# A change to a kernel

A Trainium2 kernel in raw Bass. Each change is traced through the code before it is run; then its result is given, and at the end why.

## The inputs

From the reference program:

~~~python
kernel_name = 'mk_xattn_ffn_d2_seqx_r8_b44a02'
~~~

The reference program's inputs, by name, type and shape:

~~~text
x: float32 [64, 64, 128]
ctx_1024: float32 [64, 64, 128]
mask_1x1xSxS2_ik0: int32 [1, 1, 64, 64]
mask_BxSxS2_ik1: int32 [64, 64, 64]
L0_xattn_w_q: float32 [128, 128]
L0_xattn_w_k: float32 [128, 128]
L0_xattn_w_v: float32 [128, 128]
L0_xattn_w_o: float32 [128, 128]
L0_ffn_w_router: float32 [8, 128]
L0_ffn_w1: float32 [128, 2048]
L0_ffn_w2: float32 [2048, 128]
L1_xattn_wq_kernel: float32 [128, 128]
L1_xattn_wq_bias: float32 [128]
L1_xattn_wk_kernel: float32 [128, 128]
L1_xattn_wk_bias: float32 [128]
L1_xattn_wv_kernel: float32 [128, 128]
L1_xattn_wv_bias: float32 [128]
L1_xattn_wo_kernel: float32 [128, 128]
L1_xattn_wo_bias: float32 [128]
L1_ffn_router_w: float32 [8, 128]
L1_ffn_w1: float32 [8, 128, 512]
L1_ffn_w2: float32 [8, 512, 128]
~~~

## The kernel

This version passes the check below. Parts that the changes do not touch are left out, as marked.

~~~python
import numpy as np
import concourse.bass as bass
from concourse import mybir
from contextlib import ExitStack
F32, F16, BF16 = mybir.dt.float32, mybir.dt.float16, mybir.dt.bfloat16
I32, U32 = mybir.dt.int32, mybir.dt.uint32
ALU, ACT, AX = mybir.AluOpType, mybir.ActivationFunctionType, mybir.AxisListType
B, S, D, H = 64, 64, 128, 16
HD = D // H
P = 128
T = B * S
NT = T // P
SB = 4
ST_TOK = SB * S
STEPS = B // SB
PAIRS = SB // 2
G = 4
HPG = H // G
HP = H // 2
STACK = 4
E = 8
FF = (256, 512)
FT = tuple(f // P for f in FF)
SLOT_TILES = 72
FU = 8
ROW = D + 2
CAP = T + P
SPARE_TILE = E * CAP
YROWS = 2 * T
LN_UP = 512.0
W_UP = 2.0 ** 13
DOWN = 2.0 ** -21
MASKED = -(2.0 ** 60)
class Signal:
    def __init__(self, sem, per):
        self.sem, self.per = sem, per
    def after(self, n, k=None):
        return n * self.per + (self.per if k is None else k)
def build(nc, a, out):
    ctx = ExitStack()
    with ctx:
        def sb(name, shape, dt=F32):
            return ctx.enter_context(nc.sbuf_tensor(name, shape, dt))
        def ps(name):
            return ctx.enter_context(nc.psum_tensor(name, [P, 512], F32))
        def sem(name):
            return ctx.enter_context(nc.semaphore(name))
        def signal(name, per=1):
            return Signal(sem(name), per)
        slots_dram = [nc.dram_tensor(f"slots{l}", [SPARE_TILE + P, ROW], F32, kind="Internal").ap() for l in range(2)]
        y_dram = [nc.dram_tensor(f"experts_out{l}", [YROWS, D], F32, kind="Internal").ap() for l in range(2)]
# ... lines 52 to 59 left out
        headmask = cst[:, P:P + 4]
# ... lines 61 to 63 left out
        spare = cst[:, P + 4 + E + SLOT_TILES:P + 4 + E + SLOT_TILES + 2]
# ... lines 65 to 70 left out
        stage = sb("stage", [P, 4096])
# ... lines 72 to 79 left out
        NCOL = 19
# ... lines 81 to 104 left out
        kq = [sb(f"kq{p}", [P, G, 2 * ST_TOK], F16) for p in range(2)]
        pick = sb("pick", [P, 4, G, STACK, 32], F16)
        kbd = [sb(f"kbd{p}", [P, G, SB, HPG, S], F16) for p in range(2)]
# ... lines 108 to 115 left out
        p_f = sb("p_f", [P, HP, ST_TOK])
# ... lines 117 to 139 left out
        ra = stage[:, 0:256].rearrange("p (t e) -> p t e", e=E)
        rb = stage[:, 256:512].rearrange("p (t e) -> p t e", e=E)
        rsm = stage[:, 1280:1280 + 8 * NT].rearrange("p (k t) -> p k t", t=NT)
        gate = sb("gate", [P, 2, NT])
        cnt = sb("cnt", [P, 8, E])
        cnt_i = sb("cnt_i", [P, E], I32)
        tcmp, tadd = (stage[:, c:c + SLOT_TILES * E].rearrange("p (i e) -> p i e", e=E) for c in (2304, 2304 + SLOT_TILES * E))
        texp = sb("texp", [P, SLOT_TILES])
        texp_i = sb("texp_i", [P, SLOT_TILES], I32)
        first = sb("first", [P, SLOT_TILES])
        first_i = sb("first_i", [P, SLOT_TILES], I32)
        run_i = sb("run_i", [P, E], I32)
        xs = [sb(f"xs{p}", [P, ROW]) for p in range(FU)]
# ... lines 153 to 155 left out
        h_hi = [p_hi[:, 2 * p:2 * p + 2, :].rearrange("p h t -> p (h t)") for p in range(2)]
        h_lo = [p_lo[:, 2 * p:2 * p + 2, :].rearrange("p h t -> p (h t)") for p in range(2)]
        ys = [p_f[:, 4 + p // 2, (p % 2) * D:(p % 2 + 1) * D] for p in range(FU)]
        dst = sb("dst", [P, FU], U32)
        YT, YB = 4, 3
        yb = [stage[:, p * 2 * YT * D:(p + 1) * 2 * YT * D].rearrange("p (t k d) -> p t k d", k=2, d=D) for p in range(YB)]
        fill = stage[:, 4096 - ROW:]
        W01 = ctx.enter_context(nc.psum_tensor("W01", [P, 1024], F32))
        W = [W01[:, 0:512], W01[:, 512:1024], ps("W2"), ps("W3")]
        SC = [ps(f"SC{i}") for i in range(2)]
        SCT = [ps(f"SCT{i}") for i in range(2)]
        ld = {k: sem("ld_" + k) for k in ("ctx", "x", "cst", "attn", "bias", "m0", "m1")}
        N_FFW = 5
        ld_ffw = [sem(f"ld_ffw{i}") for i in range(N_FFW)]
        pre_dve = sem("pre_dve")
        pre_act = sem("pre_act")
# ... lines 172 to 179 left out
        xt_lo = signal("xt_lo")
        kq_mm = signal("kq_mm")
        kq_hi = signal("kq_hi")
        kq_lo = signal("kq_lo")
        sk_mm = signal("sk_mm", G)
        sk_ev = signal("sk_ev", G)
        kb_v = signal("kb_v", 3 * G)
        kb_a = signal("kb_a", G)
        cdup = signal("cdup", 2)
        v_mm = signal("v_mm")
        vh = signal("vh", 2)
        vl = signal("vl", 2)
        s_mm = signal("s_mm", 4)
        mx = signal("mx", 4)
# ... lines 194 to 209 left out
        chosen = signal("chosen", 3)
# ... lines 211 to 220 left out
        rr_dve = sem("rr_dve")
# ... lines 222 to 242 left out
        NCH = NT // YT
        CTX, WQ, WK, WV, WO, WR, W1, W2 = 0, (1, 8), (2, 9), (3, 10), (4, 11), (5, 12), (6, 13), (7, 14)
        BQ, BK, BV, BO = 15, 16, 17, 18
        ESC, KAPV, OSC, RSC, GSC, HS, YSC, BKS, BQS, BOS = range(10)
        class Chain:
            def __init__(self, eng, sm):
                self.eng, self.sem, self.n = eng, sm, 0
            def __call__(self, ins):
                ins.then_inc(self.sem, 1)
                self.n += 1
                return self.n
            def wait(self, n=None):
                self.eng.wait_ge(self.sem, self.n if n is None else n)
        mark = {}
        def wait_step(eng, sig, l, j, k=None):
            if isinstance(j, int):
                j = min(j, STEPS - 1)
                if l * STEPS + j < 0:
                    return
            eng.wait_ge(sig.sem, sig.after(l * STEPS + j, k))
        def apart(eng):
            eng.sem_inc(passed, 1)
        def steps(eng, body, between=None):
            for i in range(6):
                body(i, i % 2)
                if between:
                    between(i)
            with eng.Fori(6, STEPS - 3, 2) as i:
                body(i, 0)
                body(i + 1, 1)
            for i in range(STEPS - 2, STEPS + 5):
                body(i, i % 2)
                if between:
                    between(i)
        def in_range(j):
            return not isinstance(j, int) or 0 <= j < STEPS
# ... lines 279 to 281 left out
        def prologue_sync(sp):
# ... lines 283 to 287 left out
            sp.dma_start(x[:, :, :], a["x"].rearrange("(t p) d -> p t d", p=P)).then_inc(ld["x"], 16)
            sp.dma_start(stage[:, 0:2048], w_dram[0, "w1"]).then_inc(ld_ffw[0], 16)
            sp.dma_start(stage[:, 2048:4096].rearrange("p (k d) -> p k d", d=D), w_dram[0, "w2"]).then_inc(ld_ffw[1], 16)
            sp.wait_ge(pre_pe, NT // 4)
            sp.dma_start(stage2.rearrange("p (e h) -> p e h", e=E), w_dram[1, "w1"]).then_inc(ld_ffw[2], 16)
            sp.wait_ge(pre_dve, mark["ffw_lo", 1])
            sp.dma_start(stage[:, :].rearrange("p (k d) -> p k d", d=D), w_dram[1, "w2"]).then_inc(ld_ffw[3], 16)
            sp.wait_ge(pre_dve, mark["ffw_lo", 2])
            sp.dma_start(mask1, a["mask1"].rearrange("(t p) k -> p t k", p=P)).then_inc(ld["m1"], 16)
            sp.wait_ge(pre_dve, mark["fill"])
            for l in range(2):
                sp.dma_start(slots_dram[l][SPARE_TILE:SPARE_TILE + P, :], fill).then_inc(filled, 16)
        def prologue_act_loads(act):
            act.dma_start(cst[:, :], a["const_f32"]).then_inc(ld["cst"], 16)
            act.dma_start(cst_f, a["const_tables"]).then_inc(ld["cst"], 16)
            for i, k in enumerate(("bq", "bk", "bv", "bo")):
                act.dma_start(bias_col[:, i:i + 1], a[k].rearrange("(p a) -> p a", a=1)).then_inc(ld["bias"], 16)
                for r in range(3):
                    act.dma_start(bias_row[r:r + 1, i, :], a[k].rearrange("(a n) -> a n", a=1)).then_inc(ld["bias"], 16)
            for b in range(2):
                act.dma_start(mask0[b * S:(b + 1) * S, :], a["mask0"]).then_inc(ld["m0"], 16)
        def amax_of(c, col, src):
            return c(nc.vector.tensor_reduce(amax[:, col:col + 1], src, AX.XY if len(src.shape) > 2 else AX.X, ALU.max,
                                             apply_absolute_value=True))
        def scales(c, cols):
# ... lines 313 to 317 left out
            if lo == CTX:
                c(nc.vector.tensor_tensor(pw[:, WQ[1]:WO[1] + 1], pw[:, WQ[1]:WO[1] + 1], pw[:, BQ:BO + 1], ALU.max))
                c.wait()
            c(nc.vector.reciprocal(scl[:, lo:hi], pw[:, lo:hi]))
            c.wait()
            c(nc.vector.tensor_scalar(scl[:, lo:hi], scl[:, lo:hi], W_UP, None, ALU.mult))
            c.wait()
        ATTN_W = [(w, l, n + 4 * l, c) for l in range(2) for n, (w, c) in enumerate(((wq, WQ), (wk, WK), (wv, WV), (wo, WO)))]
        FFW = [(w1, 0, W1, stage[:, 0:2048]), (w2, 0, W2, stage[:, 2048:4096]), (w1, 1, W1, stage2), (w2, 1, W2, stage[:, :])]
        HI_DONE = NT // 4 + 8 + 2 + 1
        def dst_src(w, l, s, n):
            src = attn_f[:, n, :]
            return w[l][s][:, :], src
        def prologue_dve(dve):
# ... lines 332 to 338 left out
            mark["zeroed"] = c.n
            c.wait()
            for p in range(2):
                for h2 in range(2):
# ... lines 343 to 372 left out
            for l in range(2):
                dve.wait_ge(pre_act, NT // 4 + 8 + l + 1)
                c(nc.vector.scalar_tensor_tensor(out=wr[l][1][:, :], in0=rt_f[:, l, :], scalar=scl[:, WR[l]:WR[l] + 1],
                                                 in1=wr[l][0][:, :], op0=ALU.mult, op1=ALU.subtract))
            c.wait()
            eye = ident.rearrange("p (g x) -> p g x", g=G)
            for b_, blocks in enumerate(((0, 1), (2,), (0, 2), (1,))):
                for k in blocks:
                    c(nc.vector.tensor_copy(pick[:, b_, :, k, :], eye))
            for l in range(2):
                def col(k, l=l):
                    return der[:, l, k:k + 1]
                def product(k, xs_, f, l=l):
                    c(nc.vector.tensor_tensor(col(k), xs_[0], xs_[1], ALU.mult))
                    c.wait()
                    for y in xs_[2:]:
                        c(nc.vector.tensor_tensor(col(k), col(k), y, ALU.mult))
                        c.wait()
                    c(nc.vector.tensor_scalar(col(k), col(k), f, None, ALU.mult))
                    c.wait()
                pc = {k: pw[:, v:v + 1] for k, v in (("c", CTX), ("q", WQ[l]), ("k", WK[l]), ("v", WV[l]), ("o", WO[l]), ("r", WR[l]))}
                sc_ = {k: scl[:, v:v + 1] for k, v in (("c", CTX), ("q", WQ[l]), ("k", WK[l]), ("v", WV[l]), ("o", WO[l]))}
# ... lines 395 to 403 left out
            for n, (i, k) in enumerate(((0, BQS), (1, BKS), (3, BOS))):
                dstb, t3 = bias3[:, n, :], brow_t[:, i, :]
                part = brow_parts[0][:, i, :]
                c(nc.vector.tensor_scalar(part, bias_row[:, i, :], der[0:3, 1, k:k + 1], None, ALU.mult))
                c.wait()
                for r in range(3):
                    c(nc.vector.tensor_copy(dstb, part))
                    c.wait()
                    if r == 0:
                        c(nc.vector.tensor_scalar(t3, dstb, ident[0:3, 0:1], None, ALU.mult))
                    else:
                        c(nc.vector.scalar_tensor_tensor(out=t3, in0=dstb, scalar=ident[0:3, r:r + 1], in1=t3,
                                                         op0=ALU.mult, op1=ALU.add))
                    c.wait()
                    if r < 2:
                        nxt = brow_parts[r + 1][:, i, :]
                        c(nc.vector.tensor_tensor(nxt, part, dstb, ALU.subtract))
                        c.wait()
                        part = nxt
                c(nc.vector.tensor_copy(dstb, t3))
            dve.wait_ge(ld["m0"], 32)
            c(nc.vector.tensor_scalar(biasn0[:, :], mask0[:, :], 0.0, MASKED, ALU.is_equal, ALU.mult))
            mark["biasn0"] = c.n
            c.wait()
            mark["attn_ready"] = c.n
            mark["pre_dve"] = c.n
            c.wait()
            return c
        def between_dve(dve, c, i):
            if i == 0:
                for n in range(2):
                    w, l, col, src = FFW[n]
                    dve.wait_ge(ld_ffw[n], 16)
                    amax_of(c, col[l], src)
                mark["ffw_amax", 0] = c.n
            if i in (STEPS - 2, STEPS - 1):
                n = 2 + i - (STEPS - 2)
                w, l, col, src = FFW[n]
                dve.wait_ge(ld_ffw[n], 16)
                amax_of(c, col[l], src)
                mark["ffw_amax", 1] = c.n
            if i in (1, STEPS):
                l = int(i == STEPS)
                dve.wait_ge(pre_pool, 3 + l)
                scales(c, (W1[l], W2[l] + 1))
                mark["ffw_scale", l] = c.n
                p1, p2 = pw[:, W1[l]:W1[l] + 1], pw[:, W2[l]:W2[l] + 1]
                c(nc.vector.tensor_scalar(der[:, l, GSC:GSC + 1], p1, 1.0 / (LN_UP * W_UP), None, ALU.mult))
                c(nc.vector.tensor_scalar(der[:, l, HS:HS + 1], scl[:, W1[l]:W1[l] + 1], 2.0 ** -7, None, ALU.mult))
                c(nc.vector.tensor_tensor(der[:, l, YSC:YSC + 1], p1, p2, ALU.mult))
                c.wait()
                c(nc.vector.tensor_scalar(der[:, l, YSC:YSC + 1], der[:, l, YSC:YSC + 1], 2.0 ** 7 / W_UP ** 2, None, ALU.mult))
            if i in (2, 3, STEPS + 1, STEPS + 2):
                n = {2: 0, 3: 1, STEPS + 1: 2, STEPS + 2: 3}[i]
                w, l, col, src = FFW[n]
                dve.wait_ge(pre_act, HI_DONE + n + 1)
                c(nc.vector.scalar_tensor_tensor(out=w[l][1][:, :], in0=src, scalar=scl[:, col[l]:col[l] + 1],
                                                 in1=w[l][0][:, :], op0=ALU.mult, op1=ALU.subtract))
                mark["ffw_lo", n] = c.n
            if i == STEPS + 2:
                c.wait()
                c(nc.vector.memset(fill, 0.0))
                c.wait()
                c(nc.vector.tensor_copy(fill[:, D:ROW], spare))
                mark["fill"] = c.n
                c.wait()
        def between_pool(pool, i):
            if i in (0, STEPS - 1):
                l = int(i > 0)
                pool.wait_ge(pre_dve, mark["ffw_amax", l])
                cols = slice(W1[l], W2[l] + 1)
                nc.gpsimd.partition_all_reduce(amax[:, cols], amax[:, cols], P, bass.bass_isa.ReduceOp.absmax).then_inc(pre_pool, 1)
        def between_act(act, i):
            n = {2: 0, 3: 1, STEPS + 1: 2, STEPS + 2: 3}.get(i)
            if n is not None:
                w, l, col, src = FFW[n]
                act.wait_ge(pre_dve, mark["ffw_scale", l])
                nc.scalar.activation(w[l][0][:, :], src, ACT.Copy, scale=scl[:, col[l]:col[l] + 1]).then_inc(pre_act, 1)
        def mask1_dve(dve, c):
            dve.wait_ge(ld["m1"], 16)
            c(nc.vector.tensor_scalar(biasn1[:, :, :], mask1.rearrange("p (t k) -> p t k", k=S), 0.0, MASKED, ALU.is_equal, ALU.mult))
            mark["biasn1"] = c.n
        def mask1_pe(pe):
            pe.wait_ge(pre_dve, mark["biasn1"])
            for u in range(NT // 8):
                if u >= 2:
                    pe.wait_ge(pre_act, HI_DONE + 4 + u - 1)
                for t in range(8):
                    last = nc.tensor.transpose(W[2 + u % 2][0:S, t * S:(t + 1) * S].bitcast(BF16), biasn1[:, 8 * u + t, :], ident_b)
                last.then_inc(pre_pe, 1)
            pe.wait_ge(pre_act, HI_DONE + 4 + NT // 8)
        def mask1_act(act):
            for u in range(NT // 8):
                act.wait_ge(pre_pe, NT // 4 + 2 + u)
                nc.scalar.activation(biast1[:, u * 1024:(u + 1) * 1024], W[2 + u % 2][0:S, :].bitcast(BF16), ACT.Copy).then_inc(pre_act, 1)
        def prologue_pool(pool):
            absmax = bass.bass_isa.ReduceOp.absmax
            pool.wait_ge(pre_dve, mark["amax"])
            nc.gpsimd.partition_all_reduce(amax[:, :], amax[:, :], P, absmax).then_inc(pre_pool, 1)
        def prologue_act(act):
# ... lines 504 to 515 left out
            mark["pre_act"] = c.n
            c.wait()
        def prologue_pe(pe):
            pe.wait_ge(ld["ctx"], 16)
# ... lines 520 to 530 left out
        def tok(j):
            return j * ST_TOK, j * PAIRS
        LOGITS = slice(ST_TOK, ST_TOK + PAIRS * E)
        RANKS = slice(LOGITS.stop, LOGITS.stop + (PAIRS + 1) * E)
        def attn_pe(pe, l):
            def scores(j, p, u):
                hf_, pair = u // 2, u % 2
                bank = SC[pair]
                if u >= 2:
                    wait_step(pe, mx, l, j, u - 1)
                else:
                    wait_step(pe, mx, l, j - 1, u + 3)
                wait_step(pe, kb_v, l, j, 6 * (hf_ + 1))
                wait_step(pe, kb_a, l, j, 2 * (hf_ + 1))
                msk = biasn0[:, :] if l == 0 else biasn1[:, j * PAIRS + pair, :]
                nc.tensor.matmul(bank[:, :].rearrange("p (h k) -> p h k", k=S), ident_b,
                                 msk.unsqueeze(1).to_broadcast([P, 8, S]), start=True, stop=True)
                for gl in range(2):
                    g = 2 * hf_ + gl
                    for b2 in range(2):
# ... lines 551 to 598 left out
            def transposes(bank, src, sig, n=2):
                for t in range(n):
                    last = nc.tensor.transpose(bank[:, t * P:(t + 1) * P], src(t), ident)
                last.then_inc(sig.sem, 1)
            def proj(out_, pairs_):
                for k, (lhs, rhs) in enumerate(pairs_):
                    last = nc.tensor.matmul(out_, lhs, rhs, start=(k == 0), stop=(k == len(pairs_) - 1))
                return last
            ones3 = ones_b[0:3, :].unsqueeze(1).to_broadcast([3, 2, P])
            def keys_queries(j):
                c_hi, c_lo = ctx_hi[:, bass.ds(j * ST_TOK, ST_TOK)], ctx_lo[:, bass.ds(j * ST_TOK, ST_TOK)]
                for w, o0, r_hi_, r_lo_, bi in ((wk, 0, c_hi, c_lo, 1), (wq, ST_TOK, x_hi[:, :], x_lo[:, :], 0)):
                    w_hi, w_lo = w[l][0][:, :], w[l][1][:, :]
                    last = proj(W[2][:, o0:o0 + ST_TOK], [(w_hi, r_hi_), (w_hi, r_lo_), (w_lo, r_hi_)])
                    if l == 1:
                        last = nc.tensor.matmul(W[2][:, o0:o0 + ST_TOK].rearrange("p (a b) -> p a b", a=2),
                                                bias3[:, bi, :], ones3, start=False, stop=True, skip_group_check=True)
                last.then_inc(kq_mm.sem, 1)
            def stack(j, g):
                if g == 0:
                    wait_step(pe, kq_lo, l, j)
                if g >= 2:
                    wait_step(pe, sk_ev, l, j, g - 1)
                elif g == 1:
                    wait_step(pe, xr, l, j - 3)
                    wait_step(pe, top, l, j - 4)
                    wait_step(pe, ranked, l, j - 5, 2)
                for w in range(2):
                    o_ = W[2 + g % 2][:, w * ST_TOK:(w + 1) * ST_TOK]
                    last = proj(o_, [(pick[:, 2 * w + s_, g].rearrange("p k x -> p (k x)"), nat[:, s_, w * ST_TOK:(w + 1) * ST_TOK])
                                     for s_ in range(2)])
                last.then_inc(sk_mm.sem, 1)
            def body(i, p):
# ... lines 632 to 670 left out
                if in_range(i + 1):
                    wait_step(pe, ln1, l, i + 1)
                    wait_step(pe, sk_ev, l, i, 3)
                    transposes(W[2], lambda t: xn[:, t, :], xt_mm)
                if in_range(i):
                    scores(i, p, 0)
                    scores(i, p, 1)
                if in_range(i):
                    wait_step(pe, sk_ev, l, i)
                else:
                    wait_step(pe, xr, l, i - 3)
# ... lines 682 to 717 left out
        def attn_act(act, l):
            def exponentials(j, g):
                wait_step(act, st_mm, l, j, g + 1)
                if g == 0:
                    wait_step(act, pv_mm, l, j - 1)
                wait_step(act, pl, l, j - 1, g + 1)
                src = SCT[g % 2][:, :].rearrange("p (h q) -> p h q", h=2)
                nc.scalar.activation(p_f[:, 2 * g:2 * g + 2, :], src, ACT.Exp, scale=der[:, l, ESC:ESC + 1]).then_inc(ex.sem, 1)
                nc.scalar.activation(p_hi[:, 2 * g:2 * g + 2, :], src, ACT.Exp, scale=der[:, l, ESC:ESC + 1]).then_inc(ex.sem, 1)
            def stack(j, p, g):
                wait_step(act, sk_mm, l, j, g + 1)
                if g == 0:
                    wait_step(act, st_mm, l, j - 2)
                nc.scalar.activation(kq[p][:, g, :], W[2 + g % 2][:, :], ACT.Copy).then_inc(sk_ev.sem, 1)
            def last_head(j, p, g):
                wait_step(act, sk_ev, l, j, g + 1)
                nc.scalar.activation(kbd[p][:, g, :, 3, :], kq[p][:, g, 0:ST_TOK].rearrange("p (b k) -> p b k", k=S), ACT.Copy,
                                     scale=headmask[:, 3:4]).then_inc(kb_a.sem, 1)
            def context_twice(j):
                wait_step(act, v_mm, l, j - 1)
                for cd, c_ in ((cd_hi, ctx_hi), (cd_lo, ctx_lo)):
                    src = c_[:, bass.ds(j * ST_TOK, ST_TOK)].rearrange("p (b k) -> p b k", k=S)
                    nc.scalar.activation(cd[:, :, :, :], src.unsqueeze(2).to_broadcast([P, SB, 2, S]), ACT.Copy).then_inc(cdup.sem, 1)
            def keys_queries(j):
                wait_step(act, kq_mm, l, j)
                wait_step(act, sk_mm, l, j - 1)
                nc.scalar.activation(nat[:, 0, :], W[2][:, :], ACT.Copy, scale=DOWN).then_inc(kq_hi.sem, 1)
            def x_halves(j):
                wait_step(act, xt_mm, l, j)
                wait_step(act, kq_mm, l, j - 1)
                nc.scalar.activation(x_hi[:, :], W[2][:, 0:ST_TOK], ACT.Copy, scale=LN_UP).then_inc(xt_hi.sem, 1)
            def body(i, p):
                if in_range(i - 1):
                    wait_step(act, nt_mm, l, i - 1)
                    wait_step(act, st_mm, l, i - 2)
                    nc.scalar.activation(nmt[:, :], W[0][0:3 * H, 0:P].bitcast(BF16), ACT.Copy).then_inc(nt_ev.sem, 1)
                if in_range(i):
                    context_twice(i)
                if in_range(i - 1):
                    exponentials(i - 1, 0)
                if in_range(i):
                    stack(i, p, 0)
                    stack(i, p, 1)
                    last_head(i, p, 0)
                    last_head(i, p, 1)
                if in_range(i - 2):
                    wait_step(act, ot_mm, l, i - 2)
                    wait_step(act, oo_mm, l, i - 3)
                    nc.scalar.activation(o_hi[:, :], W[0][:, 0:ST_TOK], ACT.Identity, bias=bv_col[:, l:l + 1]).then_inc(ot_hi.sem, 1)
                if in_range(i - 1):
                    exponentials(i - 1, 1)
                if in_range(i - 3):
                    wait_step(act, rt_mm, l, i - 3)
                    wait_step(act, lg_mm, l, i - 4)
                    nc.scalar.activation(r_hi[:, :], W[1][:, 0:ST_TOK], ACT.Copy, scale=LN_UP).then_inc(rt_hi.sem, 1)
                if in_range(i):
                    stack(i, p, 2)
                    stack(i, p, 3)
                    last_head(i, p, 2)
                    last_head(i, p, 3)
                if in_range(i - 1):
                    exponentials(i - 1, 2)
                if in_range(i + 1):
                    x_halves(i + 1)
                if in_range(i):
                    wait_step(act, v_mm, l, i)
# ... lines 784 to 796 left out
        def attn_dve(dve, l, pre):
            def stats(sig, which, src, l_, j):
                apart(dve)
                for t in range(2):
                    nc.vector.bn_stats(stat[:, which, t, :], src(t)).then_inc(sig.sem, 1)
                for t in range(2):
                    dve.wait_ge(sig.sem, sig.after(l * STEPS + j, t + 1))
                    apart(dve)
                    nc.vector.bn_aggr(mv[:, which, t, :], stat[:, which, t, :]).then_inc(sig.sem, 1)
                dve.wait_ge(sig.sem, sig.after(l * STEPS + j, 4))
                nc.vector.tensor_scalar(ve[:, which, :], mv[:, which, :, 1], 1e-5, None, ALU.add).then_inc(sig.sem, 1)
            def norm(sig, rsig, which, src, dst_, l_, j):
                wait_step(dve, rsig, l, j)
                for t in range(2):
                    nc.vector.tensor_scalar(dst_(t), src(t), mv[:, which, t, 0:1], rs[:, which, t:t + 1],
                                            ALU.subtract, ALU.mult).then_inc(sig.sem, 1)
            def ln1_stats(j):
                stats(ln1, 0, lambda t: x[:, j * PAIRS + t, :], l, j)
            def ln1_norm(j):
                wait_step(dve, xt_mm, l, j - 1)
                norm(ln1, rs1, 0, lambda t: x[:, j * PAIRS + t, :], lambda t: xn[:, t, :], l, j)
            def lo_of(out_, in0, s_, in1, sig, op0=ALU.mult):
                nc.vector.scalar_tensor_tensor(out=out_, in0=in0, scalar=s_, in1=in1, op0=op0, op1=ALU.subtract).then_inc(sig.sem, 1)
            def x_halves(j):
                wait_step(dve, xt_hi, l, j)
                lo_of(x_lo[:, :], W[2][:, 0:ST_TOK], LN_UP, x_hi[:, :], xt_lo)
            def largest(j, u):
                wait_step(dve, s_mm, l, j, u + 1)
                nc.vector.tensor_reduce(nmax[:, u % 2, 8 * (u // 2):8 * (u // 2) + 8],
                                        SC[u % 2][:, :].rearrange("p (h k) -> p h k", k=S), AX.X, ALU.max,
                                        negate=True).then_inc(mx.sem, 1)
            def heads_apart(j, p, g):
                wait_step(dve, sk_ev, l, j, g + 1)
                for h in range(3):
                    nc.vector.tensor_scalar(kbd[p][:, g, :, h, :], kq[p][:, g, 0:ST_TOK].rearrange("p (b k) -> p b k", k=S), headmask[:, h:h + 1], None,
                                            ALU.mult).then_inc(kb_v.sem, 1)
            def sums(j):
                wait_step(dve, pv_mm, l, j)
                for b2 in range(2):
                    nc.vector.reciprocal(rden[rows_of[b2], :, :], num[b2][:, :, :, HD]).then_inc(pvn.sem, 1)
            def outputs(j, b2):
                if b2 == 0:
                    wait_step(dve, ot_mm, l, j - 1)
                wait_step(dve, pvn, l, j, b2 + 1)
                nc.vector.tensor_tensor(o[rows_of[b2], :, :].rearrange("p r (h c) -> p r h c", c=HD), num[b2][:, :, :, 0:HD],
                                        rden[rows_of[b2], :, :].unsqueeze(3).to_broadcast([S, PAIRS, H, HD]), ALU.mult).then_inc(pvn.sem, 1)
# ... lines 843 to 846 left out
            def keys_queries(j):
                wait_step(dve, kq_hi, l, j)
                lo_of(nat[:, 1, :], W[2][:, :], DOWN, nat[:, 0, :], kq_lo)
            def body(i, p):
# ... lines 851 to 853 left out
                    wait_step(dve, kept, l, j - 1)
                    norm(ln2, rs2, 1, lambda t: x[:, j * PAIRS + t, :], lambda t: xn2[:, t, :], l, j)
                if in_range(i + 1):
                    ln1_stats(i + 1)
                if in_range(i):
                    heads_apart(i, p, 0)
                    heads_apart(i, p, 1)
                if in_range(i - 2):
                    wait_step(dve, ot_hi, l, i - 2)
                    lo_of(o_lo[:, :], W[0][:, 0:ST_TOK], bv_col[:, l:l + 1], o_hi[:, :], ot_lo, ALU.add)
                if in_range(i - 4):
                    wait_step(dve, chosen, l, i - 4)
                    wait_step(dve, rank_mm, l, i - 5)
                    nc.vector.tensor_tensor(onehot[:, :, :, :].rearrange("p t k e -> p (t k) e"),
                                            iota8.unsqueeze(1).to_broadcast([P, 2 * PAIRS, E]),
                                            chosen_f[:, :, :].rearrange("p t k -> p (t k)").unsqueeze(2).to_broadcast([P, 2 * PAIRS, E]),
                                            ALU.is_equal).then_inc(hot.sem, 1)
                if in_range(i + 1):
                    ln1_norm(i + 1)
                if in_range(i):
                    heads_apart(i, p, 2)
                    heads_apart(i, p, 3)
                    largest(i, 0)
                if in_range(i - 3):
                    wait_step(dve, rt_hi, l, i - 3)
                    lo_of(r_lo[:, :], W[1][:, 0:ST_TOK], LN_UP, r_hi[:, :], rt_lo)
                if in_range(i):
                    largest(i, 1)
# ... lines 882 to 952 left out
            if l:
                wait_step(dve, ranked, 0, STEPS - 1)
                dve.wait_ge(rr_dve, mark["route_texp", 0])
            nc.vector.tensor_copy(run[:, :], base8).then_inc(run_set, 1)
# ... lines 957 to 967 left out
            def power(which, lsig, rsig, j):
                wait_step(pool, lsig, l, j, 5)
                nc.gpsimd.tensor_tensor(rs[:, which, :], ve[:, which, :], half[:, :], ALU.pow).then_inc(rsig.sem, 1)
# ... lines 971 to 973 left out
                def send(t):
                    for k in range(2):
                        pool.indirect_dma_start(slots_dram[l], bass.IndirectOffsetOnAxis(ap=slot_u[1 - p][:, t, k:k + 1], axis=0),
                                                rows[1 - p][:, t, :], None).then_inc(scattered.sem, 16)
# ... lines 978 to 1010 left out
                    wait_step(pool, ln2, l, j)
                    apart(pool)
                    nc.gpsimd.tensor_copy(rows[1 - p][:, :, 0:D], xn2[:, :, :]).then_inc(kept.sem, 1)
                    nc.gpsimd.tensor_copy(rows[1 - p][:, :, D], token2[:, bass.ds(j * PAIRS, PAIRS)]).then_inc(kept.sem, 1)
            power(0, ln1, rs1, 0)
            steps(pool, body, (lambda i: between_pool(pool, i)) if l == 0 else None)
        def route_dve(dve, l, c):
            def step(ins):
                c(ins)
                c.wait()
            ve_ = nc.vector
            bc = lambda v: v.to_broadcast([P, NT, E])
            step(ve_.tensor_tensor(cnt[:, 0, :], run[:, :], base8, ALU.subtract))
            step(ve_.tensor_copy(run_i[:, :], run[:, :]))
            mark["route_counts", l] = c.n
            step(ve_.tensor_scalar(cnt_i[:, :], cnt[:, 0, :], P - 1.0, None, ALU.add))
            step(ve_.tensor_scalar(cnt_i[:, :], cnt_i[:, :], 7, None, ALU.arith_shift_right))
            step(ve_.tensor_copy(cnt[:, 1, :], cnt_i[:, :]))
            for r_, s_ in enumerate((1, 2, 4)):
                a_, b_ = cnt[:, 1 + r_, :], cnt[:, 2 + r_, :]
                step(ve_.tensor_copy(b_[:, 0:s_], a_[:, 0:s_]))
                step(ve_.tensor_tensor(b_[:, s_:], a_[:, s_:], a_[:, 0:E - s_], ALU.add))
            incl = cnt[:, 4, :]
            step(ve_.tensor_scalar(cnt[:, 5, :], cnt[:, 1, :], -float(P), float(CAP), ALU.mult, ALU.add))
            step(ve_.tensor_tensor(tcmp, iotat.unsqueeze(2).to_broadcast([P, SLOT_TILES, E]),
                                   incl.unsqueeze(1).to_broadcast([P, SLOT_TILES, E]), ALU.is_ge))
            step(ve_.tensor_reduce(texp[:, :], tcmp[:, :, 0:E - 1], AX.X, ALU.add))
            step(ve_.tensor_copy(texp_i[:, :], texp[:, :]))
            step(ve_.tensor_tensor(tadd, tcmp, cnt[:, 5, :].unsqueeze(1).to_broadcast([P, SLOT_TILES, E]), ALU.mult))
            step(ve_.tensor_reduce(first[:, :], tadd, AX.X, ALU.add))
            step(ve_.scalar_tensor_tensor(out=first[:, :], in0=iotat, scalar=float(P), in1=first[:, :], op0=ALU.mult, op1=ALU.add))
            step(ve_.tensor_scalar(first_i[:, :], first[:, :], float(SPARE_TILE), None, ALU.min))
            mark["route_texp", l] = c.n
            wait_step(dve, chosen, l, STEPS - 1)
            step(ve_.tensor_tensor(ra, lg8[:, :, :], bc(lg8[:, :, 0:1]), ALU.subtract))
            mark["route_exp", l] = c.n
            dve.wait_ge(rr_act, l + 1)
            step(ve_.tensor_reduce(rsm[:, 0, :], rb, AX.X, ALU.add))
            step(ve_.tensor_tensor(rsm[:, 1, :], rb[:, :, 0], rb[:, :, 1], ALU.add))
            if l == 1:
                step(ve_.scalar_tensor_tensor(out=rsm[:, 1, :], in0=rsm[:, 0, :], scalar=1e-9, in1=rsm[:, 1, :], op0=ALU.mult, op1=ALU.add))
            step(ve_.reciprocal(rsm[:, 2, :], rsm[:, 1, :]))
            for k in range(2):
                step(ve_.tensor_tensor(gate[:, k, :], rb[:, :, k], rsm[:, 2, :], ALU.mult))
            mark["route_gate", l] = c.n
        def route_act(act, l):
            act.wait_ge(rr_dve, mark["route_exp", l])
            nc.scalar.activation(rb, ra, ACT.Exp, scale=der[:, l, RSC:RSC + 1]).then_inc(rr_act, 1)
        LAG_G, LAG_H, LAG_D, LAG_Y = 2, 3, 4, 5
        def tiles(eng, body, before=None):
# ... lines 1061 to 1073 left out
        def in_tiles(i):
            return not isinstance(i, int) or 0 <= i < SLOT_TILES
        def wait_sent(eng, l, i, u):
            if l or not isinstance(i, int) or i >= FU:
                eng.wait_ge(y_out[u], (i // FU + l * (SLOT_TILES // FU)) * 16)
        def wait_tile(eng, sig, l, i, k=None):
            eng.wait_ge(sig.sem, sig.after(l * SLOT_TILES + i, k))
        def expert_sync(sp, l, row_regs):
            sp.wait_ge(rr_dve, mark["route_counts", l])
            sp.load(row_regs, run_i[0:1, :])
            for e in range(E):
                row = sp.snap(row_regs[e], min_val=e * CAP, max_val=e * CAP + T)
                sp.dma_start(slots_dram[l][bass.ds(row, P), :], fill).then_inc(spared, 16)
            sp.wait_ge(rr_dve, mark["route_texp", l])
            wait_step(sp, scattered, l, STEPS - 1)
            sp.wait_ge(spared, 16 * E * (l + 1))
            sp.wait_ge(filled, 32)
            row = {}
            def load_rows(i):
                if isinstance(i, int) and i == SLOT_TILES:
                    return
                sp.load(row_regs, first_i[0:1, bass.ds(i, FU)])
                for k in range(FU):
                    row[k] = sp.snap(row_regs[k], min_val=0, max_val=SPARE_TILE)
            def body(i, u):
                if not in_tiles(i):
                    return
                sp.wait_ge(f_mm.sem, f_mm.after(l * (SLOT_TILES + FU) + i))
                sp.wait_ge(fdst.sem, fdst.after(l * (SLOT_TILES + FU) + i))
                sp.dma_start(xs[u][:, :], slots_dram[l][bass.ds(row[u], P), :]).then_inc(xs_ld[u], 16)
            tiles(sp, body, load_rows)
        def wt(eng, sig, l, i, k=None, back=0):
            n = l * (SLOT_TILES + FU) + FU + i - back
            eng.wait_ge(sig.sem, sig.after(n, k))
        def expert_pe(pe, l, expert_regs):
# ... lines 1109 to 1114 left out
            def load_experts(i):
                lo = 0 if isinstance(i, int) and i == 0 else -LAG_D
                hi = 0 if isinstance(i, int) and i == SLOT_TILES else FU
                pe.load(expert_regs[lo + LAG_D:hi + LAG_D], texp_i[0:1, bass.ds(i + lo, hi - lo)])
                for k in range(lo, hi):
                    expert[k] = pe.snap(expert_regs[k + LAG_D], min_val=0, max_val=E - 1)
            def body(i, u):
                p, q = u % 2, 1 - u % 2
                if in_tiles(i):
                    pe.wait_ge(xs_ld[u], (i // FU + 1 + l * (SLOT_TILES // FU)) * 16)
                    nc.tensor.transpose(W[p][:, 0:P], xs[u][:, 0:D], ident).then_inc(f_mm.sem, 1)
                if in_tiles(i - 1):
# ... lines 1127 to 1147 left out
        def expert_act(act, l):
# ... lines 1149 to 1152 left out
            def body(i, u):
# ... lines 1154 to 1159 left out
                if in_tiles(i - LAG_Y):
                    j, v = i - LAG_Y, (u - LAG_Y) % FU
                    wt(act, fd_mm, l, j)
                    wait_sent(act, l, j, v)
                    nc.scalar.activation(ys[v], SCT[q][:, 0:D], ACT.Copy, scale=der[:, l, YSC:YSC + 1]).then_inc(fy.sem, 1)
                if in_tiles(i):
                    wt(act, f_mm, l, i)
                    wt(act, fu_mm, l, i, back=2)
                    nc.scalar.activation(xs_hi[p][:, :], W[p][:, 0:P], ACT.Copy, scale=LN_UP).then_inc(fx_hi.sem, 1)
            tiles(act, body)
        def expert_dve(dve, l):
            for _ in range(FU):
                dve.sem_inc(fx_lo.sem, 1)
                dve.sem_inc(fh_hi.sem, 1)
                dve.sem_inc(fh_lo.sem, 1)
                dve.sem_inc(fdst.sem, 1)
            def body(i, u):
                p, q = u % 2, 1 - u % 2
                if in_tiles(i - LAG_H):
                    j = i - LAG_H
                    wt(dve, fg, l, j)
                    wt(dve, fd_mm, l, j, back=2)
                    nc.vector.tensor_scalar(h_hi[q][:, 0:FF[l]], hf[q][:, 0:FF[l]], der[:, l, HS:HS + 1], None, ALU.mult).then_inc(fh_hi.sem, 1)
                if in_tiles(i):
                    dve.wait_ge(xs_ld[u], (i // FU + 1 + l * (SLOT_TILES // FU)) * 16)
                    wait_sent(dve, l, i, u)
                    nc.vector.scalar_tensor_tensor(out=dst[:, u:u + 1], in0=xs[u][:, D + 1:D + 2], scalar=texp[:, bass.ds(i, 1)],
                                                   in1=xs[u][:, D:D + 1], op0=ALU.not_equal, op1=ALU.add).then_inc(fdst.sem, 1)
                if in_tiles(i - LAG_H):
                    j = i - LAG_H
                    wt(dve, fh_hi, l, j)
                    nc.vector.scalar_tensor_tensor(out=h_lo[q][:, 0:FF[l]], in0=hf[q][:, 0:FF[l]], scalar=der[:, l, HS:HS + 1],
                                                   in1=h_hi[q][:, 0:FF[l]], op0=ALU.mult, op1=ALU.subtract).then_inc(fh_lo.sem, 1)
                if in_tiles(i):
                    wt(dve, fx_hi, l, i)
                    wt(dve, fu_mm, l, i, back=2)
                    nc.vector.scalar_tensor_tensor(out=xs_lo[p][:, :], in0=W[p][:, 0:P], scalar=LN_UP, in1=xs_hi[p][:, :],
                                                   op0=ALU.mult, op1=ALU.subtract).then_inc(fx_lo.sem, 1)
            tiles(dve, body)
        def expert_pool(pool, l):
            def body(i, u):
                j, v = i - LAG_Y, (u - LAG_Y) % FU
                if in_tiles(j):
                    wt(pool, fy, l, j)
                    wt(pool, fdst, l, j)
                    apart(pool)
                    pool.indirect_dma_start(y_dram[l], bass.IndirectOffsetOnAxis(ap=dst[:, v:v + 1], axis=0), ys[v], None,
                                            bounds_check=YROWS - 1, oob_is_err=False).then_inc(y_out[v], 16)
            tiles(pool, body)
        def combine_sync(sp, l):
            for u in range(FU):
                sp.wait_ge(y_out[u], 16 * (l + 1) * (SLOT_TILES // FU))
            for ch in range(NCH):
                m = l * NCH + ch
                if m >= YB:
                    sp.wait_ge(comb, m - YB + 1)
                r0 = 2 * ch * YT * P
                sp.dma_start(yb[m % YB], y_dram[l][r0:r0 + 2 * YT * P, :].rearrange("(t p k) d -> p t k d", p=P, k=2)).then_inc(y_ld[m % YB], 16)
        def combine_dve(dve, l):
            for m in range(l * NCH, (l + 1) * NCH):
                dve.wait_ge(y_ld[m % YB], 16 * (m // YB + 1))
                for t in range(YT):
                    n = (m - l * NCH) * YT + t
                    nc.vector.scalar_tensor_tensor(out=x[:, n, :], in0=yb[m % YB][:, t, 0, :], scalar=gate[:, 0, n:n + 1],
                                                   in1=x[:, n, :], op0=ALU.mult, op1=ALU.add).then_inc(added1, 1)
        def combine_act(act, l):
            act.wait_ge(rr_dve, mark["route_gate", l])
            for m in range(l * NCH, (l + 1) * NCH):
                act.wait_ge(y_ld[m % YB], 16 * (m // YB + 1))
                for t in range(YT):
                    n = (m - l * NCH) * YT + t
                    y2 = yb[m % YB][:, t, 1, :]
                    nc.scalar.activation(y2, y2, ACT.Copy, scale=gate[:, 1, n:n + 1]).then_inc(weighed2, 1)
        def combine_pool(pool, l):
            for m in range(l * NCH, (l + 1) * NCH):
                n = (m - l * NCH) * YT
                pool.wait_ge(added1, (m + 1) * YT)
                pool.wait_ge(weighed2, (m + 1) * YT)
                nc.gpsimd.tensor_tensor(x[:, n:n + YT, :], x[:, n:n + YT, :], yb[m % YB][:, :, 1, :], ALU.add).then_inc(comb, 1)
        block = ctx.enter_context(nc.Block())
        @block.vector
        def _(dve):
            pre = prologue_dve(dve)
            c = Chain(dve, rr_dve)
            dve.wait_ge(ld["x"], 16)
            for l in range(2):
                attn_dve(dve, l, pre)
                wait_step(dve, ranked, l, STEPS - 1)
                route_dve(dve, l, c)
                if l == 0:
                    mask1_dve(dve, pre)
                expert_dve(dve, l)
                combine_dve(dve, l)
        @block.gpsimd
        def _(pool):
            prologue_pool(pool)
            pool.wait_ge(pre_dve, mark["pre_dve"])
            nc.gpsimd.iota(token2[:, :], pattern=[[2 * P, NT]], base=0, channel_multiplier=2,
                           allow_small_or_imprecise_dtypes=True).then_inc(pre_pool, 1)
            pool.wait_ge(pre_pool, 2)
            for l in range(2):
                attn_pool(pool, l)
                expert_pool(pool, l)
                combine_pool(pool, l)
        @block.scalar
        def _(act):
            prologue_act_loads(act)
            prologue_act(act)
            for l in range(2):
                attn_act(act, l)
                route_act(act, l)
                expert_act(act, l)
                if l == 0:
                    mask1_act(act)
                combine_act(act, l)
        @block.tensor
        def _(pe):
            prologue_pe(pe)
            expert_regs = [pe.alloc_register(f"expert{k}") for k in range(FU + LAG_D)]
            for l in range(2):
                attn_pe(pe, l)
                pe.wait_ge(rr_dve, mark["route_texp", l])
                expert_pe(pe, l, expert_regs)
                if l == 0:
                    mask1_pe(pe)
        @block.sync
        def _(sp):
            prologue_sync(sp)
            row_regs = [sp.alloc_register(f"first_row{k}") for k in range(FU)]
            for l in range(2):
                expert_sync(sp, l, row_regs)
                combine_sync(sp, l)
            for ch in range(NCH):
                t0 = ch * YT
                sp.wait_ge(comb, NCH + ch + 1)
                sp.dma_start(out[t0 * P:(t0 + YT) * P, :].rearrange("(t p) d -> p t d", p=P), x[:, t0:t0 + YT, :]).then_inc(stored, 16)
            sp.wait_ge(stored, 16 * NCH)
# ... lines 1297 to 1304 left out
    spare = P + 4 + E + SLOT_TILES
# ... lines 1306 to 1318 left out
def kernel(**inputs):
# ... lines 1320 to 1335 left out
    for k, v in arrays.items():
        v = np.ascontiguousarray(v)
        feeds[f"in_{k}"] = v
        aps[k] = nc.dram_tensor(f"in_{k}", v.shape, mybir.dt.from_np(v.dtype), kind="ExternalInput").ap()
    out = nc.dram_tensor("out_0", (T, D), F32, kind="ExternalOutput").ap()
# ... lines 1341 to 1344 left out
~~~

## The check

Each version is built for the chip and then run in the instruction-level simulator with its race detector on. The run must end, and the outputs must be finite and agree with the reference within bounds. A version can fail by a data race, a semaphore race, a deadlock, NaN or inf, wrong values, a read of memory that it has not written, or a refusal by the build. The simulator fills memory that was never written with NaN and refuses most reads of bytes that still belong to an earlier tile.

## Change 1, to the kernel above

~~~diff
--- before.py
+++ after.py
@@ -143,7 +143,8 @@
         gate = sb("gate", [P, 2, NT])
         cnt = sb("cnt", [P, 8, E])
         cnt_i = sb("cnt_i", [P, E], I32)
-        tcmp, tadd = (stage[:, c:c + SLOT_TILES * E].rearrange("p (i e) -> p i e", e=E) for c in (2304, 2304 + SLOT_TILES * E))
+        tcmp, tadd = (p_f[:, :, :].rearrange("p h t -> p (h t)")[:, c:c + SLOT_TILES * E].rearrange("p (i e) -> p i e", e=E)
+                      for c in (0, SLOT_TILES * E))
         texp = sb("texp", [P, SLOT_TILES])
         texp_i = sb("texp_i", [P, SLOT_TILES], I32)
         first = sb("first", [P, SLOT_TILES])
@@ -159,7 +160,7 @@
         dst = sb("dst", [P, FU], U32)
         YT, YB = 4, 3
         yb = [stage[:, p * 2 * YT * D:(p + 1) * 2 * YT * D].rearrange("p (t k d) -> p t k d", k=2, d=D) for p in range(YB)]
-        fill = stage[:, 4096 - ROW:]
+        fill = sb("fill", [P, ROW])[:, :]
         W01 = ctx.enter_context(nc.psum_tensor("W01", [P, 1024], F32))
         W = [W01[:, 0:512], W01[:, 512:1024], ps("W2"), ps("W3")]
         SC = [ps(f"SC{i}") for i in range(2)]
@@ -183,8 +184,8 @@
         kq_lo = signal("kq_lo")
         sk_mm = signal("sk_mm", G)
         sk_ev = signal("sk_ev", G)
-        kb_v = signal("kb_v", 3 * G)
-        kb_a = signal("kb_a", G)
+        kb_v = signal("kb_v", 3 * G // 2)
+        kb_a = signal("kb_a", G // 2)
         cdup = signal("cdup", 2)
         v_mm = signal("v_mm")
         vh = signal("vh", 2)
@@ -426,6 +427,10 @@
             mark["biasn0"] = c.n
             c.wait()
             mark["attn_ready"] = c.n
+            c(nc.vector.memset(fill, 0.0))
+            c.wait()
+            c(nc.vector.tensor_copy(fill[:, D:ROW], spare))
+            mark["fill"] = c.n
             mark["pre_dve"] = c.n
             c.wait()
             return c
@@ -453,20 +458,13 @@
                 c(nc.vector.tensor_tensor(der[:, l, YSC:YSC + 1], p1, p2, ALU.mult))
                 c.wait()
                 c(nc.vector.tensor_scalar(der[:, l, YSC:YSC + 1], der[:, l, YSC:YSC + 1], 2.0 ** 7 / W_UP ** 2, None, ALU.mult))
-            if i in (2, 3, STEPS + 1, STEPS + 2):
-                n = {2: 0, 3: 1, STEPS + 1: 2, STEPS + 2: 3}[i]
+            if i in (2, 3, STEPS + 1, STEPS + 5):
+                n = {2: 0, 3: 1, STEPS + 1: 2, STEPS + 5: 3}[i]
                 w, l, col, src = FFW[n]
                 dve.wait_ge(pre_act, HI_DONE + n + 1)
                 c(nc.vector.scalar_tensor_tensor(out=w[l][1][:, :], in0=src, scalar=scl[:, col[l]:col[l] + 1],
                                                  in1=w[l][0][:, :], op0=ALU.mult, op1=ALU.subtract))
                 mark["ffw_lo", n] = c.n
-            if i == STEPS + 2:
-                c.wait()
-                c(nc.vector.memset(fill, 0.0))
-                c.wait()
-                c(nc.vector.tensor_copy(fill[:, D:ROW], spare))
-                mark["fill"] = c.n
-                c.wait()
         def between_pool(pool, i):
             if i in (0, STEPS - 1):
                 l = int(i > 0)
@@ -540,8 +538,8 @@
                     wait_step(pe, mx, l, j, u - 1)
                 else:
                     wait_step(pe, mx, l, j - 1, u + 3)
-                wait_step(pe, kb_v, l, j, 6 * (hf_ + 1))
-                wait_step(pe, kb_a, l, j, 2 * (hf_ + 1))
+                wait_step(pe, kb_v, l, j, 3 * (hf_ + 1))
+                wait_step(pe, kb_a, l, j, hf_ + 1)
                 msk = biasn0[:, :] if l == 0 else biasn1[:, j * PAIRS + pair, :]
                 nc.tensor.matmul(bank[:, :].rearrange("p (h k) -> p h k", k=S), ident_b,
                                  msk.unsqueeze(1).to_broadcast([P, 8, S]), start=True, stop=True)
@@ -730,8 +728,8 @@
                     wait_step(act, st_mm, l, j - 2)
                 nc.scalar.activation(kq[p][:, g, :], W[2 + g % 2][:, :], ACT.Copy).then_inc(sk_ev.sem, 1)
             def last_head(j, p, g):
-                wait_step(act, sk_ev, l, j, g + 1)
-                nc.scalar.activation(kbd[p][:, g, :, 3, :], kq[p][:, g, 0:ST_TOK].rearrange("p (b k) -> p b k", k=S), ACT.Copy,
+                wait_step(act, sk_ev, l, j, g + 2)
+                nc.scalar.activation(kbd[p][:, g:g + 2, :, 3, :], kq[p][:, g:g + 2, 0:ST_TOK].rearrange("p g (b k) -> p g b k", k=S), ACT.Copy,
                                      scale=headmask[:, 3:4]).then_inc(kb_a.sem, 1)
             def context_twice(j):
                 wait_step(act, v_mm, l, j - 1)
@@ -759,7 +757,6 @@
                     stack(i, p, 0)
                     stack(i, p, 1)
                     last_head(i, p, 0)
-                    last_head(i, p, 1)
                 if in_range(i - 2):
                     wait_step(act, ot_mm, l, i - 2)
                     wait_step(act, oo_mm, l, i - 3)
@@ -774,7 +771,6 @@
                     stack(i, p, 2)
                     stack(i, p, 3)
                     last_head(i, p, 2)
-                    last_head(i, p, 3)
                 if in_range(i - 1):
                     exponentials(i - 1, 2)
                 if in_range(i + 1):
@@ -826,9 +822,9 @@
                                         SC[u % 2][:, :].rearrange("p (h k) -> p h k", k=S), AX.X, ALU.max,
                                         negate=True).then_inc(mx.sem, 1)
             def heads_apart(j, p, g):
-                wait_step(dve, sk_ev, l, j, g + 1)
+                wait_step(dve, sk_ev, l, j, g + 2)
                 for h in range(3):
-                    nc.vector.tensor_scalar(kbd[p][:, g, :, h, :], kq[p][:, g, 0:ST_TOK].rearrange("p (b k) -> p b k", k=S), headmask[:, h:h + 1], None,
+                    nc.vector.tensor_scalar(kbd[p][:, g:g + 2, :, h, :], kq[p][:, g:g + 2, 0:ST_TOK].rearrange("p g (b k) -> p g b k", k=S), headmask[:, h:h + 1], None,
                                             ALU.mult).then_inc(kb_v.sem, 1)
             def sums(j):
                 wait_step(dve, pv_mm, l, j)
@@ -857,7 +853,6 @@
                     ln1_stats(i + 1)
                 if in_range(i):
                     heads_apart(i, p, 0)
-                    heads_apart(i, p, 1)
                 if in_range(i - 2):
                     wait_step(dve, ot_hi, l, i - 2)
                     lo_of(o_lo[:, :], W[0][:, 0:ST_TOK], bv_col[:, l:l + 1], o_hi[:, :], ot_lo, ALU.add)
@@ -872,7 +867,6 @@
                     ln1_norm(i + 1)
                 if in_range(i):
                     heads_apart(i, p, 2)
-                    heads_apart(i, p, 3)
                     largest(i, 0)
                 if in_range(i - 3):
                     wait_step(dve, rt_hi, l, i - 3)
@@ -1014,7 +1008,7 @@
                     nc.gpsimd.tensor_copy(rows[1 - p][:, :, D], token2[:, bass.ds(j * PAIRS, PAIRS)]).then_inc(kept.sem, 1)
             power(0, ln1, rs1, 0)
             steps(pool, body, (lambda i: between_pool(pool, i)) if l == 0 else None)
-        def route_dve(dve, l, c):
+        def route_dve(dve, l, c, pre):
             def step(ins):
                 c(ins)
                 c.wait()
@@ -1041,6 +1035,9 @@
             step(ve_.scalar_tensor_tensor(out=first[:, :], in0=iotat, scalar=float(P), in1=first[:, :], op0=ALU.mult, op1=ALU.add))
             step(ve_.tensor_scalar(first_i[:, :], first[:, :], float(SPARE_TILE), None, ALU.min))
             mark["route_texp", l] = c.n
+            if l == 0:
+                between_dve(dve, pre, STEPS + 5)
+                pre.wait()
             wait_step(dve, chosen, l, STEPS - 1)
             step(ve_.tensor_tensor(ra, lg8[:, :, :], bc(lg8[:, :, 0:1]), ALU.subtract))
             mark["route_exp", l] = c.n
@@ -1245,7 +1242,7 @@
             for l in range(2):
                 attn_dve(dve, l, pre)
                 wait_step(dve, ranked, l, STEPS - 1)
-                route_dve(dve, l, c)
+                route_dve(dve, l, c, pre)
                 if l == 0:
                     mask1_dve(dve, pre)
                 expert_dve(dve, l)
~~~

### Trace

1. Hunks in order.
- `tcmp`, `tadd` move from `stage` columns 2304..3455 to `p_f` flattened, columns 0..575 and 576..1151.
- `fill` becomes its own SBUF tensor [128, 130].
- `kb_v` goes from 12 to 6 per step, `kb_a` from 4 to 2.
- The `fill` memset and the copy of `spare` move into `prologue_dve`, with `mark["fill"]`.
- `between_dve`: `ffw_lo` 3 moves from i = 18 to i = 21, and the fill block is removed.
- `scores` waits for `kb_v` at `3 * (hf_ + 1)` and `kb_a` at `hf_ + 1`.
- `last_head` and `heads_apart` cover groups g:g+2 and wait for `sk_ev` at `g + 2`. The calls for g = 1 and 3 are removed.
- `route_dve` takes `pre` and, for l = 0, calls `between_dve(dve, pre, STEPS + 5)` and `pre.wait()` after `route_texp`.

2. Counts of `kb_v` and `kb_a`. `3 * G // 2` is 6 and `G // 2` is 2. DVE increments `kb_v` 3 times in `heads_apart(i, p, 0)` and 3 times in `heads_apart(i, p, 2)`. ACT increments `kb_a` once per `last_head`, twice a step. For j = 0, u = 0 and 1 wait for `kb_v` ≥ 3 and `kb_a` ≥ 1, which covers groups 0 and 1. For u = 2 and 3 the values are 6 and 2. At j = 7, l = 0, hf_ = 0 the values are 45 and 15. At j = 15, l = 1, hf_ = 1 they are 192 and 64, the totals. `scores` reads `g = 2 * hf_ + gl`, the pair just covered. `transposed_scores` is left out, and any wait it holds on these semaphores is not visible.

3. The `sk_ev` waits. With g = 0 the wait is for count 2 of the step (both `stack` copies), with g = 2 for count 4. On ACT, `stack(i, p, 0)` and `stack(i, p, 1)` are issued before `last_head(i, p, 0)`, so the engine waits only on its own earlier instructions. On DVE, can the later wait close a cycle? The old code called `heads_apart(i, p, 1)` directly after g = 0 and waited for count 2 at that same point, before any other DVE work, and likewise for count 4 before `largest`. Only the first three instructions start later.

4. Operand shapes. `kbd[p][:, g:g + 2, :, h, :]` is [128, 2, 4, 64] and the input is [128, 2, 4, 64], fp16 in SBUF, three free dims each. The Trainium skill, in "SBUF — State Buffer", describes an operand as a 4-D layout whose steps fit 16 bits. The steps here are 1024, 256, 1 and 512, 64, 1. Neither operand touches PSUM.

5. `tcmp`/`tadd` in `p_f`. `p_f` holds 8 × 256 = 2048 columns, so 1152 fits. Both are written before being read: `is_ge` writes `tcmp`, `mult` writes `tadd`, each under `step`, which waits. `ys[p]` starts at column (4 + p // 2) × 256, so `ys[0]` is 1024..1151. This overlaps `tadd` (576..1151).
- ACT writes `ys[0]` after `wt(act, fd_mm, l, j)`. PE reaches `expert_pe` only after `pe.wait_ge(rr_dve, mark["route_texp", l])`, and the last read of `tadd` precedes that mark. ACT also passed `route_exp`.
- Layer 1 writes `tadd` over `ys[0]`, which the layer 0 scatter reads. `combine_sync` waits for every `y_out[u]` at 144, and `combine_dve` waits for `y_ld`, before DVE enters layer 1.
- ACT's last `exponentials(15, g)` writes `p_f`. DVE's `sums(15)` waits for `pv_mm`, and the `pl` signal guards `p_f` reuse. The lines that read `p_f` and increment `pl` are left out. The printed chain `pv_mm`, `outputs`, `ot_hi`, `ranked` of step 15 lies ahead of `route_dve`, so the attention use is over.

6. `fill`. It adds 520 bytes per partition, and the total cannot be formed. `spare` is part of `cst`, and the prologue already reads `ident` before this point. The memset, `c.wait()`, copy and `c.wait()` are ordered. SP waits for `mark["ffw_lo", 2]` and then `mark["fill"]`, which is now the smaller value and is already met. `mark["pre_dve"]` equals it. `expert_sync` reads `fill` later on the same queue. The `yb` views end at column 3072 and never mattered to it.

7. The moved `ffw_lo` 3. `steps` runs `range(14, 21)`, so i = 21 never comes from the loop, and the explicit call runs it once. In that call only `i in (2, 3, STEPS + 1, STEPS + 5)` matches, giving n = 3 with `src = stage[:, :]`. It waits for `pre_act` ≥ `HI_DONE + 4` = 23. ACT still produces that increment at its i = 18, inside `attn_act`, after `mark["ffw_scale", 1]` from DVE's i = 16. The later `pre_act` increments in `mask1_act` depend on `biasn1`, which DVE issues after this wait, so 23 has one meaning. No cycle forms.

8. Who overwrites `stage` around that read? The move of `tcmp`, `tadd` and `fill` leaves `ra` (0..255), `rb` (256..511), `rsm` and `yb`.
- `ra` is written after `pre.wait()`, which waits for the instruction's own completion.
- `rb` is written by ACT after `route_exp`, later still, and ACT's own read at i = 18 was awaited through `pre_act`.
- `yb` loads follow `y_out`, after the expert phase, which needs DVE's `fdst`.
- `cnt`, `texp`, `first` and `run_i` are separate tensors.
- Whether `onehot`, `rows`, `slot_u` or `mask1` alias `stage` is left out. The `mask1` load waits for `ffw_lo` 2, the read of `stage2`, which is unchanged.

9. Is `stage` loaded before the read? The load with `ld_ffw[3]` is awaited by DVE at i = 15 in `amax_of`. The read sees the layer 1 `w2` intact.

10. Readers of the result. `w2[1][1]` is read by PE in layer 1's experts, after `route_texp` of layer 1, which DVE reaches after `pre.wait()`. `mark["biasn1"]` is computed from `c.n` at build time, and the vector block is traced first, so every mark set there exists when other engines use it.

11. Waits that left with the fill block. Three `c.wait()` calls at i = 18 are gone. The first covered `ffw_lo` 2 and the `YSC` write of i = 16. `pre.wait()` now covers both in `route_dve`, before `route_exp`, and layer 1 uses them much later. Between i = 17 and that point `pre_dve` has only SP's wait at `ffw_lo` 2, one in-order producer. SP no longer stalls until DVE's i = 18, so the spare-tile DMAs start earlier. They write only rows `SPARE_TILE`.. of `slots_dram`, awaited by `filled` ≥ 32.

12. Weighing. The counts agree, the aliases are ordered and no wait lacks a producer. The riskiest new access is the late read of `stage[:, :]` next to the write of `ra`, closed by `pre.wait()`. Next is the overlap of `tadd` and `ys[0]`, closed within a layer by the `route_texp` wait on PE and between the layers by the waits for `y_out` and `y_ld`. The remaining risk lies in unprinted lines: waits on `kb_v`/`kb_a`, readers of `p_f`, and SBUF room. The version is expected to pass.

Verdict before the run: it passes the check (chance of passing: 80 in 100).

### Result

The version passed the check.

## Why change 1 passed

A near version failed with a data race:

~~~text
RaceCondition: Single-core race (core 0)
WRITE(stage) without proper synchronization with prior op READ(stage) which is DVE instruction #929, but this WRITE is only synchronized with DVE instructions through #928.
Prior Instruction I-1577 : DVE TensorScalarPtr wait:S[pre_act]>=23 out=[dt.float16@w211_set:[[4096, 128], [1, 4096]]] in=[dt.float32@stage_set:[[4096, 128], [1, 4096]], dt.float32@scl_set+14:[[19, 128], [1, 1]], dt.float16@w210_set:[[4096, 128], [1, 4096]]] op0=AluOpType.mult reverse0=False op1=AluOpType.subtract reverse1=False apply_transpose=False is_tensor_scalar_addr=False is_scalar_tensor_tensor=True is_tensor_tensor_scan=False negate_second_output=False  update:S[pre_dve]++1
[cut]
~~~

From that version to this one:

~~~diff
--- before.py
+++ after.py
@@ -1038,4 +1038,5 @@
             if l == 0:
                 between_dve(dve, pre, STEPS + 5)
+                pre.wait()
             wait_step(dve, chosen, l, STEPS - 1)
             step(ve_.tensor_tensor(ra, lg8[:, :, :], bc(lg8[:, :, 0:1]), ALU.subtract))
~~~

The riskiest place is the moved `ffw_lo` 3. `between_dve(dve, pre, STEPS + 5)` now runs inside `route_dve` and reads all 4096 columns of `stage[:, :]` to form `w2[1][1]`. The next DVE write is `step(ve_.tensor_tensor(ra, lg8...))`, and `ra` is `stage[:, 0:256]`. The read increments `pre_dve`, while `step` waits only on `rr_dve`, so `pre.wait()` is the only printed line that makes the write follow the read's completion.

The near version lacks that line. Its message names I-1577, which waits `pre_act>=23` (`HI_DONE` 19 + 3 + 1), reads `stage` and writes `w211`, as DVE instruction #929. The write is synchronized only through #928. The writer is cut from the message and is likely the write of `ra`. The rule comes from the message: the write needs a wait on the earlier read, even on one engine. The Trainium skill's "VectorE: DVE Perf Modes" measures only read-after-write on this engine, so harm on a chip is not run.

In the original kernel the `c.wait()` at i = `STEPS + 2` covered this read. Moving `tcmp` and `tadd` to `p_f` (1152 of 2048 columns) and `fill` to its own tensor keeps them off `stage` before the late read.

The trace in hindsight. The forecast was right. Step 8 decided it, placing the write of `ra` behind `pre.wait()`, the line the near version lacks. Step 11 is true but incomplete in "The first covered `ffw_lo` 2 and the `YSC` write of i = 16": that `c.wait()` followed the n = 3 instruction, so it also covered `ffw_lo` 3, the read of `stage`. Step 11 is false in saying that `pre_dve` has only SP's wait at `ffw_lo` 2 in that span: SP also waits for `mark["fill"]`, and `between_act` waits for `mark["ffw_scale", 1]` at i = 17 and 18. Both values are smaller than `mark["ffw_lo", 2]`. Step 5 is false for odd p in giving the start of `ys[p]` as (4 + p // 2) × 256: those views start 128 columns later, so `ys[1]` starts at 1152 and only `ys[0]` overlaps `tadd`. Steps 2, 5, 6 and 8 rested on left-out lines (`transposed_scores`, the readers of `p_f`, the SBUF total, aliases of `stage`). The pass settles these for the build and the simulator only: the kernel fits, and no deadlock or race was reported on `kb_v`, `kb_a` or `p_f`.

To carry over. When an instruction that reads a shared scratch buffer moves later and signals on another semaphore chain, list the next writers of every alias of that buffer, on the same engine too. Check that a wait that covers the read stands before each of them on the writer's own engine, or, for a writer on the engine of the read, an explicit drain.
